# A change to a kernel

A Trainium2 kernel in raw Bass. Each change is traced through the code before it is run; then its result is given, and at the end why.

## The inputs

From the reference program:

~~~python
kernel_name = 'mk_conv_preact_d1_conv_nchw512_015b0d'
_drawn_inputs = setup_inputs
def setup_inputs(seed: int = 0):
    np.random.seed(seed)
    _w = jnp.asarray
    def _rec_inputs():
        import jax
        import jax.numpy as jnp
        _gk = jax.random.key(seed)
        x = -0.0001732 + 1 * jax.random.normal(jax.random.fold_in(_gk, 1), (4, 512, 48, 48), jnp.float32)
        return x
    x = _rec_inputs()
    def _L0_conv_setup():
        import jax, jax.numpy as jnp
        import numpy as np
        HEADS = 8
        key = jax.random.key(seed)
        ks = jax.random.split(key, 6)
        b, c, w, h = (4, 512, 48, 48)
        qc, vc = (512, 512)
        s = 1.0 / np.sqrt(c)
        return {'x': jax.random.normal(ks[0], (b, c, w, h), dtype=jnp.float32), 'Wq': jax.random.normal(ks[1], (qc, c), dtype=jnp.float32) * s, 'Wk': jax.random.normal(ks[2], (qc, c), dtype=jnp.float32) * s, 'Wv': jax.random.normal(ks[3], (vc, c), dtype=jnp.float32) * s, 'Wsc': jax.random.normal(ks[4], (vc, c), dtype=jnp.float32) * s, 'gamma': jax.random.normal(ks[5], (1, vc, 1, 1), dtype=jnp.float32)}
    _L0_conv_all = _L0_conv_setup()
    _L0_conv_in = {k: v for k, v in _L0_conv_all.items() if k in ('Wq', 'Wk', 'Wv', 'Wsc', 'gamma', )}
    del _L0_conv_all
    return {
        "x": x,
        "L0_conv_Wq": _L0_conv_in["Wq"],
        "L0_conv_Wk": _L0_conv_in["Wk"],
        "L0_conv_Wv": _L0_conv_in["Wv"],
        "L0_conv_Wsc": _L0_conv_in["Wsc"],
        "L0_conv_gamma": _L0_conv_in["gamma"],
    }
def setup_inputs(seed=0):
    import zlib
    import numpy as np
    out = dict(_drawn_inputs(seed))
    spreads = {}
    factors = {}
    for name, (base, spread) in spreads.items():
        noise = np.random.default_rng([zlib.crc32(name.encode()), seed]).standard_normal(out[name].shape)
        drawn = base * np.exp(spread * noise) if base else spread * noise
        out[name] = jnp.asarray(drawn.astype(out[name].dtype))
    for name, factor in factors.items():
        out[name] = (out[name] * factor).astype(out[name].dtype)
    return out
~~~

## The kernel

This version passes the check below. Parts that the changes do not touch are left out, as marked.

~~~python
from contextlib import ExitStack
import concourse.bass as bass
from concourse import mybir
F32 = mybir.dt.float32
F16 = mybir.dt.float16
BF16 = mybir.dt.bfloat16
ALU = mybir.AluOpType
ACT = mybir.ActivationFunctionType
AX = mybir.AxisListType
P = 128
BATCH, C, N = 4, 512, 48 * 48
HEADS = 8
D = C // HEADS
CT = C // P
BLOCKS = HEADS // 2
CH = 384
NCH = N // CH
QT = CH // P
MT = N // P
V1 = 2 * D + 1
# ... lines 21 to 27 stand in the diff
QS = 8.0
# ... lines 29 to 38 stand in the diff
        def sb(name, shape, dt):
            return ctx.enter_context(nc.sbuf_tensor(name, shape, dt))
        def sem(name):
            return ctx.enter_context(nc.semaphore(name))
        QK = sb("QK", [P, 2, 2, 4, N], F16)
        QH, KH, QB, KB = (QK[:, :, :, i, :] for i in range(4))
        V = sb("V", [P, MT, HEADS * V1], F16)
        xh = sb("xh", [P, CT, N], F16)
        xl = sb("xl", [P, CT, N], F16)
        WT = sb("WT", [P, 4, 2, CT, C], F16)
        PE32 = sb("PE32", [P, PB, PAIR], F32)
        PLO = sb("PLO", [P, PB, PAIR], F16)
        xr = sb("xr", [P, N], F32)
        gx = sb("gx", [P, CT, CH], F32)
        attn = sb("attn", [P, N], F32)
        Oe = sb("Oe", [P, 2, QT, V1], F32)
        gam = sb("gam", [P, C], F32)
        identf = sb("identf", [P, P], F32)
        identh = sb("identh", [P, P], F16)
# ... lines 58 to 61 left out
        c16 = sb("c16", [P, 4 * MT], F16)
        cT = sb("cT", [4 * MT, P], F16)
        rc = sb("rc", [P, 2, QT, 1], F32)
        stat = sb("stat", [P, CT, NCH * 6], F32)
        mv = sb("mv", [P, CT, 2], F32)
        gn = sb("gn", [P, 11, CT], F32)
        gn_mean, gn_dev, gn_sq, gn_var, gn_ve, gn_root, gn_r, gn_a, gn_b, gn_rstd, gn_bias = (
            gn[:, i, :] for i in range(11))
# ... lines 70 to 77 stand in the diff
        s_wld = sem("s_wld")
        s_gam = sem("s_gam")
        s_d = sem("s_d")
        s_hi = sem("s_hi")
        s_dfree = sem("s_dfree")
        s_score = sem("s_score")
        s_exp = sem("s_exp")
# ... lines 85 to 87 left out
        s_mx = sem("s_mx")
        s_mxf = sem("s_mxf")
        s_oe = sem("s_oe")
        s_rc = sem("s_rc")
        s_pool = sem("s_pool")
        s_post = sem("s_post")
        s_cc = sem("s_cc")
        s_ct = sem("s_ct")
# ... lines 96 to 101 stand in the diff
        s_gh = sem("s_gh")
        s_gno = sem("s_gno")
# ... lines 104 to 109 stand in the diff
        s_gs = sem("s_gs")
        s_ld = [sem(f"s_ld{i}") for i in range(3)]
        s_add = sem("s_add")
        s_st = [sem(f"s_st{i}") for i in range(3)]
        block = ctx.enter_context(nc.Block())
        class At:
# ... lines 116 to 122 stand in the diff
                self.gn = self.gn + b
                self.ring = self.ring + b * (BLOCKS + 4)
                self.qk = self.qk + b * BLOCKS
                self.mxblk = self.mxblk + b * BLOCKS
# ... lines 127 to 143 stand in the diff
                    inside = "" if last else ("", "stats", "norm", "")[j]
                    do.attend(at, b, j, following, inside)
# ... lines 146 to 150 left out
                    if inside == "stats":
                        do.root(at)
# ... lines 153 to 161 stand in the diff
                a = At()
                a.d, a.hi, a.blk, a.gs, a.gn = at.d, at.hi, at.blk, at.gs, at.gn
                a.ring, a.qk, a.mxblk = at.ring, at.qk, at.mxblk
                return a.goto_body(b)
# ... lines 166 to 171 stand in the diff
                chunk(c, False)
# ... lines 173 to 178 stand in the diff
                if inside == "norm":
                    at.gn += 1
        @block.sync
        def _(sp):
            class Do(Phases):
                def weights(self, at):
                    for i, w in enumerate((wq, wk, wv, wsc)):
                        dst = wnat[i // 2][:, (i % 2) * CT * C:(i % 2 + 1) * CT * C]
# ... lines 187 to 235 stand in the diff
                            for h in range(2):
                                hp = slice(h * D, (h + 1) * D)
                                for lane, to, parts in ((0, 0, slice(1, 3)),
                                                        (0, 2, slice(1, 4, 2)),
# ... lines 240 to 250 stand in the diff
                    sp.wait_ge(s_ct, at.mxblk)
                    for h in range(2):
                        for r in range(2):
# ... lines 254 to 263 stand in the diff
                        self.stats(at, b + 1)
                    if inside == "norm":
# ... lines 266 to 279 left out
        def _(pe):
            def claim(at, exps=True):
                if exps and not (isinstance(at.blk, int) and at.blk == 0):
                    pe.wait_ge(s_exp, exps_before(at))
                pe.wait_ge(s_dfree, at.d)
                pe.sem_inc(s_phase, 1)
            def three(dst, terms):
                n = 0
                for lhs, rhs in terms:
                    last = pe.matmul(dst, lhs, rhs, start=n == 0, stop=n == len(terms) - 1)
                    n += 1
                return last
            PARTS3 = [(0, 0), (0, 1), (1, 0)]
            xp = (xh, xl)
            class Do(Phases):
                def weights(self, at):
                    pe.wait_ge(s_const, 5)
                    pe.wait_ge(s_wld, 64)
                    for w in range(4):
                        wn = wnat[w // 2][:, (w % 2) * CT * C:(w % 2 + 1) * CT * C].rearrange(
                            "p (t c) -> p t c", t=CT)
                        for t in range(CT):
                            n = w * CT + t
                            if n >= 2:
                                pe.wait_ge(s_dfree, n - 1)
                            for o in range(CT):
                                last = pe.transpose(SL[n % 2][:, 0, o * P:(o + 1) * P],
                                                    wn[:, o, t * P:(t + 1) * P], identf[:, :])
# ... lines 308 to 314 stand in the diff
                    pe.wait_ge(s_gv, 3 * at.gs - 2)
                    pe.matmul(SL[0][:, 0, 0:CT], gmat[:, :], mv[:, :, 0], start=True, stop=True).then_inc(s_d, 1)
# ... lines 317 to 389 stand in the diff
                        pe.wait_ge(s_pack[u], PACK * (NCH // 2) * at.qk)
                    pe.wait_ge(s_crow, 64 * at.mxblk)
                    claim(at, exps=False)
                    def weigh(q, kk, first=False):
# ... lines 394 to 408 left out
                        last.then_inc(s_pfree, 1)
                    def chunk(c, first):
# ... lines 411 to 421 stand in the diff
                                                 QB[0:D + 2, par, h, bass.ds(c * CH, CH)],
                                                 start=False, stop=True)
                            last.then_inc(s_score, 1)
                            if k >= 2:
                                weigh(q, k - 2, first)
                            elif not first:
                                weigh(q - 1, MT + k - 2)
# ... lines 429 to 450 left out
        def _(act):
            class Do(Phases):
                def weights(self, at):
                    for n in range(U_W):
                        act.wait_ge(s_d, n + 1)
                        act.activation(WT[:, n // CT, 0, n % CT, :], SL[n % 2][:, 0, :], ACT.Copy,
# ... lines 457 to 463 stand in the diff
                    act.activation(gn_root, gn_ve, ACT.Sqrt).then_inc(s_gs, 1)
# ... lines 465 to 517 stand in the diff
                        act.activation(Oe[:, :, :, :],
                                       OB[:, :, 0:QT * OW].rearrange("p h (i x) -> p h i x", x=OW)[:, :, :, 0:V1],
                                       ACT.Copy).then_inc(s_oe, 1)
                    def chunk(c, first):
                        q = at.blk * NCH + c
                        for k in range(MT):
                            if k == 2 and not first:
                                evacuate(q - 1)
                            act.wait_ge(s_score, q * MT + k + 1)
                            if not (first and k < PB):
                                act.wait_ge(s_pfree, q * MT + k - PB + 1)
                            act.activation(PE32[:, k % PB, :].rearrange("p (h n) -> p h n", h=2),
                                           SL[k % 2][:, :, 0:CH], ACT.Exp, scale=1.0 / SS).then_inc(s_exp, 1)
                            if k == 6 and inside == "norm":
                                self.norm_piece(at.gn, c)
# ... lines 533 to 541 left out
        @block.vector
# ... lines 543 to 549 stand in the diff
                    for n in range(U_W):
                        dve.wait_ge(s_hi, n + 1)
                        nc.vector.scalar_tensor_tensor(
                            out=WT[:, n // CT, 1, n % CT, :], in0=SL[n % 2][:, 0, :], scalar=WS,
# ... lines 554 to 571 stand in the diff
                    def link(ins):
# ... lines 573 to 575 left out
                    dve.wait_ge(s_gst, NCH * at.gs)
# ... lines 577 to 594 left out
                    nc.vector.tensor_scalar(gn_bias, gn_b, -1.0, None, ALU.mult).then_inc(s_rstd, 1)
# ... lines 596 to 652 stand in the diff
                    nc.vector.tensor_scalar(c16[:, 0:2 * MT], cmx[:, :], -1.0 / ONE, None, ALU.mult).then_inc(s_cc, 1)
                    dve.wait_ge(s_cc, n + 2)
                    nc.vector.scalar_tensor_tensor(out=c16[:, 2 * MT:], in0=cmx[:, :], scalar=-1.0 / ONE,
# ... lines 656 to 668 stand in the diff
                        nc.vector.tensor_tensor(
                            PLO[:, k % PB, 0:SHARE], PE32[:, k % PB, 0:SHARE],
                            PE32[:, k % PB, 0:SHARE].bitcast(BF16)[:, 1:2 * SHARE:2],
                            ALU.subtract).then_inc(s_rest, 1)
                    def chunk(c, first):
# ... lines 674 to 680 stand in the diff
                                split(q - 1, MT - 1)
                            if k == 4 and not first:
                                invert(q - 1)
                            if k == 9 and inside == "stats":
                                self.stats_piece(at.gs, c)
# ... lines 686 to 706 left out
        def _(pool):
            class Do(Phases):
                def weights(self, at):
# ... lines 710 to 715 stand in the diff
                        nc.gpsimd.affine_select(out=m[:, :], in_=m[:, :], compare_op=ALU.not_equal, fill=1.0,
# ... lines 717 to 723 left out
                    nc.gpsimd.affine_select(out=g, in_=g, compare_op=ALU.is_ge, fill=0.0, base=GROUP - 1,
                                            pattern=[[GROUP, P // GROUP], [0, GROUP]], channel_multiplier=-1
# ... lines 726 to 732 stand in the diff
                def norm_piece(self, g, c):
                    pool.wait_ge(s_gh, NCH * g + c + 1)
# ... lines 735 to 760 stand in the diff
                        step = 4 + 2 * q
                        sums = Oe[:, :, :, 0:D]
                        pool.wait_ge(s_oe, q + 1)
                        nc.gpsimd.tensor_tensor(sums, sums, Oe[:, :, :, D:2 * D], ALU.add).then_inc(s_pool, 1)
# ... lines 765 to 774 left out
                    def chunk(c, first):
                        q = at.blk * NCH + c
                        for k in range(MT):
                            pool.wait_ge(s_exp, q * MT + k + 1)
                            nc.gpsimd.tensor_tensor(
                                PLO[:, k % PB, SHARE:], PE32[:, k % PB, SHARE:],
                                PE32[:, k % PB, SHARE:].bitcast(BF16)[:, 1:2 * (PAIR - SHARE):2],
                                ALU.subtract).then_inc(s_restp, 1)
                            if k == 8 and not first:
                                weigh_by(q - 1, c - 1)
                            if k == 14 and inside == "norm":
                                self.norm_piece(at.gn, c)
# ... lines 787 to 814 left out
~~~

## The check

Each version is built for the chip and then run in the instruction-level simulator with its race detector on. The run must end, and the outputs must be finite and agree with the reference within bounds. A version can fail by a data race, a semaphore race, a deadlock, NaN or inf, wrong values, a read of memory that it has not written, or a refusal by the build. The simulator fills memory that was never written with NaN and refuses most reads of bytes that still belong to an earlier tile.

## Change 1, to the kernel above

~~~diff
--- before.py
+++ after.py
@@ -21,7 +21,7 @@
 OW = V1 + 1
 PB = 3
 PAIR = 2 * CH
-PARTS = N // PAIR
+PARTS = N // CH
 GROUP = C // 32
 EPS = 1e-5
 WS = 64.0
@@ -29,10 +29,13 @@
 ONE = 256.0
 SS = QS * QS
 UNITS = NCH * MT
+TOPS = 2 * UNITS
 PACK = 6 * 16
-SHARE = 512
+SHARE = 384
 G4 = CT * CH
-U_W, U_GN, U_SC, U_V, U_QK, U_SHIFT, U_FIN = 4 * CT, 2, CT * 3, MT, NCH, 1, 3
+U_W, U_GN, U_SC, U_V, U_QK, U_FIN = 4 * CT, 2, CT * 3, MT, NCH, 3
+OPEN_TOPS = (range(0, 7), range(7, 14), range(14, 21), range(21, 29), range(29, 36))
+Q_PARTS = ((0, 1), (1, NCH // 2))
 def build(nc, x, wq, wk, wv, wsc, gamma, out):
     ctx = ExitStack()
     with ctx:
@@ -70,8 +73,9 @@
         SL = [ctx.enter_context(nc.psum_tensor(f"SL{i}", [P, 2, 512], F32)) for i in range(2)]
         MX = ctx.enter_context(nc.psum_tensor("MX", [P, 2, 512], F32))
         OB = ctx.enter_context(nc.psum_tensor("OB", [P, 2, 512], F32))
-        stage = PE32[:, :, :].rearrange("p a n -> p (a n)")[:, 0:2 * PAIR].bitcast(F16).rearrange(
+        stage = gx[:, :, :].rearrange("p t n -> p (t n)").bitcast(F16).rearrange(
             "p (s a n) -> p s a n", s=2, a=4)
+        gx3 = (gx[:, :, :], *(t[:, 0:G4].rearrange("p (t n) -> p t n", t=CT) for t in (xr, attn)))
         wnat = [t[:, :, :].rearrange("p t n -> p (t n)").bitcast(F32) for t in (xh, xl)]
         xrc = xr[:, :].rearrange("p (s n) -> p s n", s=3)
         s_const = sem("s_const")
@@ -96,6 +100,9 @@
         s_crow = sem("s_crow")
         s_pack = [sem(f"s_pack{i}") for i in range(2)]
         s_qk = sem("s_qk")
+        s_sh = sem("s_sh")
+        s_g0 = [sem(f"s_g0{i}") for i in range(3)]
+        s_gl = sem("s_gl")
         s_gx = sem("s_gx")
         s_gst = sem("s_gst")
         s_gt = sem("s_gt")
@@ -104,6 +111,7 @@
         s_rstd = sem("s_rstd")
         s_gv = sem("s_gv")
         s_mark = sem("s_mark")
+        s_spmark = sem("s_spmark")
         s_phase = sem("s_phase")
         s_gn0 = sem("s_gn0")
         s_gn = sem("s_gn")
@@ -116,7 +124,7 @@
             def __init__(self):
                 self.d = self.hi = self.blk = self.gs = self.gn = self.ring = self.qk = self.mxblk = 0
             def goto_body(self, b):
-                self.d = self.d + b * (U_GN + U_SC + U_V + BLOCKS * (U_QK + U_SHIFT + U_FIN))
+                self.d = self.d + b * (U_GN + U_SC + U_V + BLOCKS * (U_QK + U_FIN))
                 self.hi = self.hi + b * (U_V + BLOCKS * U_QK)
                 self.blk = self.blk + b * BLOCKS
                 self.gs = self.gs + b
@@ -127,17 +135,17 @@
                 return self
         def program(eng, do):
             at = At()
-            do.stats(at)
+            do.open_stats(at)
             do.weights(at)
             do.root(at)
-            do.norm(at)
-            do.shortcut(at, 0)
-            do.values(at)
-            do.qk(at, 0)
-            do.maxima(at)
+            do.open_norm(at)
+            do.qk(at, 0, 0)
+            do.qk(at, 0, 1)
+            do.opening(at)
             do.shift_parts(at)
-            do.qk(at, 1)
+            do.qk(at, 1, 0)
             do.shift(at, 0)
+            do.qk(at, 1, 1)
             def body(b, at, last):
                 for j in range(BLOCKS):
                     following = not last or j + 1 < BLOCKS
@@ -153,9 +161,11 @@
                     if j == BLOCKS - 1 and not last:
                         do.values(at)
                     if not last or j + 2 < BLOCKS:
-                        do.qk(at, (j + 2) % BLOCKS)
+                        do.qk(at, (j + 2) % BLOCKS, 0)
                     if following:
                         do.shift(at, (j + 1) % 2)
+                    if not last or j + 2 < BLOCKS:
+                        do.qk(at, (j + 2) % BLOCKS, 1)
                     if inside != "norm":
                         do.finish(at, b, j)
             def placed(b):
@@ -166,6 +176,13 @@
             with eng.Fori(0, BATCH - 1) as b:
                 body(b, placed(b), False)
             body(BATCH - 1, placed(BATCH - 1), True)
+        def pairs(eng, part, chunks):
+            lo, hi = Q_PARTS[part]
+            if hi - lo == 1:
+                chunks(lo, 0)
+            else:
+                with eng.Fori(lo, hi) as a:
+                    chunks(a, lo)
         def attend_chunks(eng, chunk):
             chunk(0, True)
             with eng.Fori(1, NCH) as c:
@@ -173,6 +190,16 @@
         def exps_before(at):
             return at.blk * UNITS
         class Phases:
+            def qk_done(self, at, part):
+                lo, hi = Q_PARTS[part]
+                at.d += 2 * (hi - lo)
+                at.hi += 2 * (hi - lo)
+                at.qk += part
+            def opened(self, at):
+                at.d += U_SC + U_V
+                at.hi += U_V
+                at.ring += CT
+                at.mxblk += 1
             def inside(self, at, inside):
                 if inside == "stats":
                     at.gs += 1
@@ -187,49 +214,74 @@
                         sp.dma_start(dst.rearrange("p (t c) -> p t c", t=CT),
                                      w.rearrange("(t p) c -> p t c", p=P)).then_inc(s_wld, 16)
                     sp.dma_start(gam[:, :], gamma.partition_broadcast(P)).then_inc(s_gam, 16)
-                def pieces(self, b, g, done, before):
-                    if not (isinstance(before[1], int) and before[1] == 0):
-                        sp.wait_ge(*before)
+                def pieces(self, b, done, before):
                     rows = x[bass.ds(b * C, C), :].rearrange("(t p) n -> p t n", p=P)
-                    def chunk(c, first):
-                        if not first:
-                            sp.wait_ge(done, NCH * g + c)
+                    with sp.Fori(0, NCH) as c:
+                        sp.wait_ge(done, before + c)
                         sp.dma_start(gx[:, :, :], rows[:, :, bass.ds(c * CH, CH)]).then_inc(s_gx, 16)
-                    attend_chunks(sp, chunk)
-                def stats(self, at, b=0):
-                    self.pieces(b, at.gs, s_gst, (s_gno, NCH * at.gs))
+                def open_stats(self, at):
+                    rows = x[0:C, :].rearrange("(t p) n -> p t n", p=P)
+                    for c in range(NCH):
+                        if c >= 3:
+                            sp.wait_ge(s_gst, c - 2)
+                        sp.dma_start(gx3[c % 3], rows[:, :, c * CH:(c + 1) * CH]).then_inc(s_g0[c % 3], 16)
                     at.gs += 1
+                def open_norm(self, at):
+                    rows = x[0:C, :].rearrange("(t p) n -> p t n", p=P)
+                    for c in range(NCH):
+                        if c < 3:
+                            sp.wait_ge(s_gst, NCH - 2 + c)
+                        else:
+                            sp.wait_ge(s_gl, c - 2)
+                        sp.dma_start(gx3[c % 3], rows[:, :, c * CH:(c + 1) * CH]).then_inc(s_g0[c % 3], 16)
+                    at.gn += 1
+                def stage_packed(self, at):
+                    for u in range(2):
+                        sp.wait_ge(s_pack[u], PACK * (NCH // 2) * at.qk)
+                    sp.sem_inc(s_spmark, 1)
+                def stats(self, at, b):
+                    self.stage_packed(at)
+                    self.pieces(b, s_gst, NCH * at.gs)
+                    at.gs += 1
+                def norm(self, at, b):
+                    self.stage_packed(at)
+                    self.pieces(b, s_gno, NCH * (at.gn - 1) + 1)
+                    at.gn += 1
                 def root(self, at):
                     at.d += U_GN
-                def norm(self, at, b=0):
-                    self.pieces(b, at.gn, s_gno, (s_gst, NCH * (at.gn + 1)))
-                    at.gn += 1
                 def piece(self, at, n):
                     if isinstance(at.ring, int) and at.ring + n // 3 == 0:
                         return
                     sp.wait_ge(s_st[n % 3], 16 * (at.ring + n // 3))
                 def shortcut(self, at, b):
+                    xv, ov = (t[bass.ds(b * C, C), :].rearrange("(a r p) n -> p a r n", p=P, r=2)
+                              for t in (x, out))
                     def load(n):
                         self.piece(at, n)
-                        sp.dma_start(xrc[:, n % 3, :], x[bass.ds(b * C + (n // 3) * P, P),
-                                     (n % 3) * PAIR:(n % 3 + 1) * PAIR]).then_inc(s_ld[n % 3], 16)
+                        sp.dma_start(xrc[:, n % 3, :].rearrange("p (r n) -> p r n", r=2),
+                                     xv[:, n % 2, :, n // 2 * CH:(n // 2 + 1) * CH]).then_inc(s_ld[n % 3], 16)
                     for n in range(3):
                         load(n)
                     for n in range(U_SC):
                         sp.wait_ge(s_add, 3 * at.ring + n + 1)
-                        sp.dma_start(out[bass.ds(b * C + (n // 3) * P, P),
-                                     (n % 3) * PAIR:(n % 3 + 1) * PAIR], xrc[:, n % 3, :]
+                        sp.dma_start(ov[:, n % 2, :, n // 2 * CH:(n // 2 + 1) * CH],
+                                     xrc[:, n % 3, :].rearrange("p (r n) -> p r n", r=2)
                                      ).then_inc(s_st[n % 3], 16)
                         if n + 3 < U_SC:
                             load(n + 3)
                     at.ring += CT
                     at.d += U_SC
+                def opening(self, at):
+                    ring = at.ring
+                    self.shortcut(at, 0)
+                    at.ring, at.d = ring, at.d - U_SC
+                    self.opened(at)
                 def values(self, at):
                     at.d += U_V
                     at.hi += U_V
-                def qk(self, at, j):
+                def qk(self, at, j, part):
                     par = j % 2
-                    with sp.Fori(0, NCH // 2) as a:
+                    def chunks(a, lo):
                         for u in range(2):
                             q0 = a * PAIR + u * CH
                             sp.wait_ge(s_qk, at.qk * NCH + a * 2 + u + 1)
@@ -240,11 +292,8 @@
                                                         (D, 0, slice(0, 3, 2))):
                                     sp.dma_start(QK[lane:lane + D, par, h, to:to + 2, bass.ds(q0, CH)],
                                                  stage[hp, u, parts, :]).then_inc(s_pack[u], 16)
-                    at.qk += 1
-                    at.d += U_QK
-                    at.hi += U_QK
-                def maxima(self, at):
-                    at.mxblk += 1
+                    pairs(sp, part, chunks)
+                    self.qk_done(at, part)
                 def shift_parts(self, at):
                     pass
                 def shift(self, at, par):
@@ -254,10 +303,10 @@
                             row = (2 * r + h) * MT
                             sp.dma_start(QB[D + r:D + r + 1, par, h, :].rearrange("o (a n) -> o a n", n=P),
                                          cT[row:row + MT, :]).then_inc(s_crow, 16)
-                    at.d += U_SHIFT
                 def attend(self, at, b, j, following, inside):
+                    for s in range(3):
+                        sp.wait_ge(s_st[s], 16 * at.ring)
                     for n in range(3):
-                        self.piece(at, n)
                         sp.dma_start(xrc[:, n, :], out[bass.ds(b * C + j * P, P), n * PAIR:(n + 1) * PAIR]
                                      ).then_inc(s_ld[n], 16)
                     if inside == "stats":
@@ -308,7 +357,7 @@
                             last.then_inc(s_d, 1)
                     at.d += U_W
                     at.hi += U_W
-                def stats(self, at):
+                def open_stats(self, at):
                     at.gs += 1
                 def root(self, at):
                     claim(at)
@@ -317,73 +366,78 @@
                     pe.wait_ge(s_gv, 3 * at.gs - 1)
                     pe.matmul(SL[1][:, 0, 0:CT], gmat[:, :], gn_var, start=True, stop=True).then_inc(s_d, 1)
                     at.d += U_GN
-                def norm(self, at):
+                def open_norm(self, at):
                     at.gn += 1
+                def sum_shortcut(self, at, d, c, n):
+                    pe.wait_ge(s_dfree, d - 1)
+                    for u in range(2):
+                        o0 = (2 * n + u) * P
+                        last = three(SL[n][:, u, 0:CH], [
+                            (WT[:, 3, wp, t, o0:o0 + P], xp[p][:, t, bass.ds(c * CH, CH)])
+                            for t in range(CT) for wp, p in PARTS3])
+                    last.then_inc(s_d, 1)
+                def sum_values(self, at, d, m, u):
+                    pe.wait_ge(s_dfree, d - 1)
+                    three(OB[:, u, :], [
+                        (xp[p][:, t, bass.ds(m * P, P)], WT[:, 2, wp, t, :])
+                        for t in range(CT) for wp, p in PARTS3]).then_inc(s_d, 1)
                 def shortcut(self, at, b):
-                    pe.wait_ge(s_gno, NCH * at.gn)
+                    pe.wait_ge(s_gno, NCH * (at.gn - 1) + 1)
                     claim(at)
-                    with pe.Fori(0, CT // 2) as a:
-                        for n in range(6):
-                            pe.wait_ge(s_dfree, at.d + a * 6 + n - 1)
-                            for u in range(2):
-                                q0 = (n % 3) * PAIR + u * CH
-                                last = three(SL[n % 2][:, u, 0:CH], [
-                                    (WT[:, 3, wp, t, bass.ds(a * 2 * P + (n // 3) * P, P)],
-                                     xp[p][:, t, q0:q0 + CH]) for t in range(CT) for wp, p in PARTS3])
-                            last.then_inc(s_d, 1)
+                    with pe.Fori(0, NCH) as c:
+                        for n in range(2):
+                            self.sum_shortcut(at, at.d + 2 * c + n, c, n)
                     at.ring += CT
                     at.d += U_SC
                 def values(self, at):
                     claim(at)
                     with pe.Fori(0, MT // 2) as a:
                         for u in range(2):
-                            pe.wait_ge(s_dfree, at.d + a * 2 + u - 1)
-                            three(SL[u][:, 0, :], [
-                                (xp[p][:, t, bass.ds(a * 2 * P + u * P, P)], WT[:, 2, wp, t, :])
-                                for t in range(CT) for wp, p in PARTS3]).then_inc(s_d, 1)
+                            self.sum_values(at, at.d + a * 2 + u, a * 2 + u, u)
                     at.d += U_V
                     at.hi += U_V
-                def qk(self, at, j):
+                def opening(self, at):
+                    for u in range(2):
+                        pe.wait_ge(s_pack[u], PACK * (NCH // 2) * at.qk)
                     claim(at)
-                    with pe.Fori(0, NCH // 2) as a:
+                    def chunk(c, first):
+                        for n in range(5):
+                            for k in OPEN_TOPS[n]:
+                                self.top(0, c * 2 * MT, c, k, not (first and k < 2))
+                            if n < 3:
+                                self.sum_values(at, at.d + c * 5 + n, c * 3 + n, n % 2)
+                            else:
+                                self.sum_shortcut(at, at.d + c * 5 + n, c, n - 3)
+                    attend_chunks(pe, chunk)
+                    self.opened(at)
+                def qk(self, at, j, part):
+                    def chunks(a, lo):
                         for u in range(2):
-                            pe.wait_ge(s_dfree, at.d + a * 2 + u - 1)
+                            pe.wait_ge(s_dfree, at.d + (a - lo) * 2 + u - 1)
                             for w in range(2):
                                 last = three(SL[u][:, w, 0:CH], [
                                     (WT[:, w, wp, t, j * P:(j + 1) * P],
                                      xp[p][:, t, bass.ds(a * PAIR + u * CH, CH)])
                                     for t in range(CT) for wp, p in PARTS3])
                             last.then_inc(s_d, 1)
-                    at.qk += 1
-                    at.d += U_QK
-                    at.hi += U_QK
-                def top(self, dst, par, c, k):
+                    if part == 0:
+                        if isinstance(at.qk, int) and at.qk == 0:
+                            pe.wait_ge(s_gl, NCH)
+                        claim(at)
+                    pairs(pe, part, chunks)
+                    self.qk_done(at, part)
+                def top(self, par, n, c, k, wait=True):
                     i, h, t = k // (2 * PARTS), k // PARTS % 2, k % PARTS
-                    for u in range(2):
-                        k0 = t * PAIR + u * CH
-                        last = pe.matmul(dst[:, u, 0:CH], QH[:, par, h, bass.ds(c * CH + i * P, P)],
-                                         KH[:, par, h, k0:k0 + CH], start=True, stop=True)
-                    last.then_inc(s_mx, 1)
-                def maxima(self, at):
-                    for u in range(2):
-                        pe.wait_ge(s_pack[u], PACK * (NCH // 2) * at.qk)
-                    claim(at)
-                    def chunk(c, first):
-                        for k in range(MT):
-                            if not (first and k < 3):
-                                pe.wait_ge(s_mxf, c * MT + k - 2)
-                            self.top((MX, SL[0], SL[1])[k % 3], 0, c, k)
-                    attend_chunks(pe, chunk)
-                    pe.wait_ge(s_mxf, UNITS)
-                    at.mxblk += 1
+                    if wait:
+                        pe.wait_ge(s_mxf, n + k - 1)
+                    pe.matmul(MX[:, k % 2, 0:CH], QH[:, par, h, bass.ds(c * CH + i * P, P)],
+                              KH[:, par, h, t * CH:(t + 1) * CH], start=True, stop=True).then_inc(s_mx, 1)
                 def shift_parts(self, at):
                     pass
                 def shift(self, at, par):
-                    claim(at)
                     pe.wait_ge(s_cc, 3 * at.mxblk)
-                    pe.transpose(SL[0][0:4 * MT, 0, :].bitcast(F16)[:, 0:P], c16[:, :], identh[:, :]
-                                 ).then_inc(s_d, 1)
-                    at.d += U_SHIFT
+                    pe.transpose(MX[0:4 * MT, 0, :].bitcast(F16)[:, 0:P], c16[:, :], identh[:, :]
+                                 ).then_inc(s_sh, 1)
                 def attend(self, at, b, j, following, inside):
                     par = j % 2
                     for u in range(2):
@@ -411,11 +465,12 @@
                         q = at.blk * NCH + c
                         for k in range(MT):
                             if following:
-                                pe.wait_ge(s_mxf, (at.mxblk * NCH + c) * MT + k)
-                                self.top(MX, 1 - par, c, k)
+                                self.top(1 - par, (at.mxblk * NCH + c) * 2 * MT, c, 2 * k)
                             if not (first and k < 2):
                                 pe.wait_ge(s_exp, q * MT + k - 1)
                             for h in range(2):
+                                if following and h:
+                                    self.top(1 - par, (at.mxblk * NCH + c) * 2 * MT, c, 2 * k + 1)
                                 pe.matmul(SL[k % 2][:, h, 0:CH], KH[:, par, h, k * P:(k + 1) * P],
                                           QH[:, par, h, bass.ds(c * CH, CH)], start=True, stop=False)
                                 last = pe.matmul(SL[k % 2][:, h, 0:CH], KB[0:D + 2, par, h, k * P:(k + 1) * P],
@@ -457,7 +512,7 @@
                                        scale=WS).then_inc(s_hi, 1)
                     at.d += U_W
                     at.hi += U_W
-                def stats(self, at):
+                def open_stats(self, at):
                     at.gs += 1
                 def root(self, at):
                     act.wait_ge(s_gv, 3 * at.gs)
@@ -465,53 +520,57 @@
                     at.d += U_GN
                 def norm_piece(self, g, c):
                     act.wait_ge(s_rstd, g + 1)
-                    act.wait_ge(s_gx, 16 * (NCH * (2 * g + 1) + c + 1))
+                    act.wait_ge(s_gx, 16 * (NCH * (2 * g - 1) + c + 1))
                     for t in range(CT):
                         last = act.activation(gx[:, t, :], gx[:, t, :], ACT.Identity,
                                               bias=gn_bias[:, t:t + 1], scale=gn_rstd[:, t:t + 1])
                     last.then_inc(s_gt, 1)
                     act.wait_ge(s_gt, NCH * g + c + 1)
                     act.activation(xh[:, :, bass.ds(c * CH, CH)], gx[:, :, :], ACT.Copy).then_inc(s_gh, 1)
-                def norm(self, at):
-                    with act.Fori(0, NCH) as c:
-                        self.norm_piece(at.gn, c)
+                def open_norm(self, at):
+                    for c in range(NCH):
+                        act.wait_ge(s_gt, c + 1)
+                        act.activation(xh[:, :, c * CH:(c + 1) * CH], gx3[c % 3], ACT.Copy).then_inc(s_gh, 1)
                     at.gn += 1
                 def shortcut(self, at, b):
                     at.ring += CT
                     at.d += U_SC
+                def take_values(self, d, m, u):
+                    act.wait_ge(s_d, d + 1)
+                    vv = V[:, bass.ds(m, 1), :].rearrange("p a (h x) -> p (a h) x", x=V1)
+                    act.activation(vv[:, :, D:2 * D], OB[:, u, :].rearrange("p (h d) -> p h d", d=D),
+                                   ACT.Copy, scale=QS / WS).then_inc(s_hi, 1)
                 def values(self, at):
                     with act.Fori(0, MT // 2) as a:
                         for u in range(2):
-                            act.wait_ge(s_d, at.d + a * 2 + u + 1)
-                            vv = V[:, bass.ds(a * 2 + u, 1), :].rearrange("p a (h x) -> p (a h) x", x=V1)
-                            act.activation(vv[:, :, D:2 * D],
-                                           SL[u][:, 0, :].rearrange("p (h d) -> p h d", d=D),
-                                           ACT.Copy, scale=QS / WS).then_inc(s_hi, 1)
+                            self.take_values(at.d + a * 2 + u, a * 2 + u, u)
                     at.d += U_V
                     at.hi += U_V
-                def qk(self, at, j):
-                    def chunks(a):
+                def opening(self, at):
+                    with act.Fori(0, NCH) as c:
+                        for n in range(3):
+                            self.take_values(at.d + c * 5 + n, c * 3 + n, n % 2)
+                    self.opened(at)
+                def qk(self, at, j, part):
+                    def chunks(a, lo):
                         for u in range(2):
-                            act.wait_ge(s_d, at.d + a * 2 + u + 1)
+                            act.wait_ge(s_d, at.d + (a - lo) * 2 + u + 1)
                             if not (isinstance(a, int) and isinstance(at.qk, int) and a + at.qk == 0):
                                 act.wait_ge(s_pack[u], PACK * (NCH // 2 * at.qk + a))
                             act.activation(stage[:, u, 1:3, :], SL[u][:, :, 0:CH],
                                            ACT.Copy, scale=QS / WS).then_inc(s_hi, 1)
-                    chunks(0)
-                    with act.Fori(1, NCH // 2) as a:
-                        chunks(a)
-                    at.qk += 1
-                    at.d += U_QK
-                    at.hi += U_QK
-                def maxima(self, at):
-                    at.mxblk += 1
+                    if part == 0 and isinstance(at.qk, int) and at.qk == 0:
+                        act.wait_ge(s_gl, NCH)
+                    if part == 0 and not isinstance(at.qk, int):
+                        act.wait_ge(s_gno, NCH * (at.gn - 1) + 1)
+                        act.wait_ge(s_gst, NCH * at.gs)
+                    pairs(act, part, chunks)
+                    self.qk_done(at, part)
                 def shift_parts(self, at):
                     pass
                 def shift(self, at, par):
-                    at.d += U_SHIFT
+                    pass
                 def attend(self, at, b, j, following, inside):
-                    for u in range(2):
-                        act.wait_ge(s_pack[u], PACK * (NCH // 2) * at.qk)
                     def evacuate(q):
                         act.wait_ge(s_pfree, (q + 1) * MT)
                         act.wait_ge(s_post, q + 1)
@@ -543,7 +602,6 @@
         def _(dve):
             class Do(Phases):
                 def weights(self, at):
-                    nc.vector.memset(gn[:, :, :], 0.0).then_inc(s_gn0, 1)
                     nc.vector.memset(QK[D:D + 2, :, :, 3, :], ONE).then_inc(s_const, 1)
                     nc.vector.memset(V[:, :, :].rearrange("p a (h x) -> p (a h) x", x=V1)[:, :, 2 * D:V1],
                                      1.0).then_inc(s_const, 1)
@@ -554,18 +612,22 @@
                             in1=WT[:, n // CT, 0, n % CT, :], op0=ALU.mult, op1=ALU.subtract
                             ).then_inc(s_dfree, 1)
                     dve.wait_ge(s_gam, 16)
-                    dve.wait_ge(s_gn0, 1)
                     nc.vector.tensor_scalar(gam[:, :], gam[:, :], 1.0 / QS, None, ALU.mult).then_inc(s_const, 1)
                     at.d += U_W
                     at.hi += U_W
                 def stats_piece(self, g, c):
-                    dve.wait_ge(s_gx, 16 * (2 * NCH * g + c + 1))
+                    dve.wait_ge(s_gx, 16 * (2 * NCH * (g - 1) + c + 1))
                     for t in range(CT):
                         last = nc.vector.bn_stats(stat[:, t, bass.ds(c * 6, 6)], gx[:, t, :])
                     last.then_inc(s_gst, 1)
-                def stats(self, at):
-                    with dve.Fori(0, NCH) as c:
-                        self.stats_piece(at.gs, c)
+                def open_stats(self, at):
+                    nc.vector.memset(gn[:, :, :], 0.0).then_inc(s_gn0, 1)
+                    for c in range(NCH):
+                        dve.wait_ge(s_g0[c % 3], 16 * (c // 3 + 1))
+                        for t in range(CT):
+                            last = nc.vector.bn_stats(stat[:, t, c * 6:c * 6 + 6], gx3[c % 3][:, t, :])
+                        last.then_inc(s_gst, 1)
+                    dve.wait_ge(s_gn0, 1)
                     at.gs += 1
                 def root(self, at):
                     steps = [(at.gs - 1) * 9]
@@ -596,57 +658,81 @@
                     dve.wait_ge(s_rstd, at.gs)
                     dve.sem_inc(s_dfree, 2)
                     at.d += U_GN
-                def norm(self, at):
+                def open_norm(self, at):
+                    def scale(c):
+                        dve.wait_ge(s_g0[c % 3], 16 * (2 + c // 3 + 1))
+                        for t in range(CT):
+                            last = nc.vector.tensor_scalar(
+                                gx3[c % 3][:, t, :], gx3[c % 3][:, t, :], gn_mean[:, t:t + 1],
+                                gn_rstd[:, t:t + 1], ALU.subtract, ALU.mult)
+                        last.then_inc(s_gt, 1)
+                    scale(0)
+                    for c in range(NCH):
+                        if c + 1 < NCH:
+                            scale(c + 1)
+                        dve.wait_ge(s_gh, c + 1)
+                        nc.vector.tensor_tensor(xl[:, :, c * CH:(c + 1) * CH], gx3[c % 3],
+                                                xh[:, :, c * CH:(c + 1) * CH], ALU.subtract).then_inc(s_gl, 1)
                     at.gn += 1
+                def add_shortcut(self, d, ring, a, n):
+                    dve.wait_ge(s_ld[n % 3], 16 * (ring + a * 2 + n // 3 + 1))
+                    dve.wait_ge(s_d, d + 1)
+                    piece = xrc[:, n % 3, :].rearrange("p (u n) -> p u n", u=2)
+                    nc.vector.scalar_tensor_tensor(
+                        out=piece, in0=SL[n % 2][:, :, 0:CH], scalar=1.0 / WS, in1=piece,
+                        op0=ALU.mult, op1=ALU.add).then_inc(s_add, 1)
+                    dve.wait_ge(s_add, 3 * ring + a * 6 + n + 1)
+                    dve.sem_inc(s_dfree, 1)
+                def rest_values(self, hi, m, u):
+                    dve.wait_ge(s_hi, hi + 1)
+                    vv = V[:, bass.ds(m, 1), :].rearrange("p a (h x) -> p (a h) x", x=V1)
+                    nc.vector.scalar_tensor_tensor(
+                        out=vv[:, :, 0:D], in0=OB[:, u, :].rearrange("p (h d) -> p h d", d=D),
+                        scalar=QS / WS, in1=vv[:, :, D:2 * D], op0=ALU.mult, op1=ALU.subtract
+                        ).then_inc(s_dfree, 1)
                 def shortcut(self, at, b):
-                    with dve.Fori(0, CT // 2) as a:
+                    with dve.Fori(0, 2) as a:
                         for n in range(6):
-                            dve.wait_ge(s_ld[n % 3], 16 * (at.ring + a * 2 + n // 3 + 1))
-                            dve.wait_ge(s_d, at.d + a * 6 + n + 1)
-                            piece = xrc[:, n % 3, :].rearrange("p (u n) -> p u n", u=2)
-                            nc.vector.scalar_tensor_tensor(
-                                out=piece, in0=SL[n % 2][:, :, 0:CH], scalar=1.0 / WS, in1=piece,
-                                op0=ALU.mult, op1=ALU.add).then_inc(s_add, 1)
-                            dve.wait_ge(s_add, 3 * at.ring + a * 6 + n + 1)
-                            dve.sem_inc(s_dfree, 1)
+                            self.add_shortcut(at.d + a * 6 + n, at.ring, a, n)
                     at.ring += CT
                     at.d += U_SC
                 def values(self, at):
                     with dve.Fori(0, MT // 2) as a:
                         for u in range(2):
-                            dve.wait_ge(s_hi, at.hi + a * 2 + u + 1)
-                            vv = V[:, bass.ds(a * 2 + u, 1), :].rearrange("p a (h x) -> p (a h) x", x=V1)
-                            nc.vector.scalar_tensor_tensor(
-                                out=vv[:, :, 0:D], in0=SL[u][:, 0, :].rearrange("p (h d) -> p h d", d=D),
-                                scalar=QS / WS, in1=vv[:, :, D:2 * D], op0=ALU.mult, op1=ALU.subtract
-                                ).then_inc(s_dfree, 1)
+                            self.rest_values(at.hi + a * 2 + u, a * 2 + u, u)
                     at.d += U_V
                     at.hi += U_V
-                def qk(self, at, j):
-                    with dve.Fori(0, NCH // 2) as a:
+                def opening(self, at):
+                    with dve.Fori(0, 2) as a:
+                        for e in range(3):
+                            c = a * 3 + e
+                            for n in range(5):
+                                for k in OPEN_TOPS[n]:
+                                    self.top(c * 2 * MT, c, k)
+                                if n < 3:
+                                    self.rest_values(at.hi + c * 3 + n, c * 3 + n, n % 2)
+                                else:
+                                    self.add_shortcut(at.d + c * 5 + n, at.ring, a, 2 * e + n - 3)
+                    self.opened(at)
+                def qk(self, at, j, part):
+                    def chunks(a, lo):
                         for u in range(2):
-                            dve.wait_ge(s_hi, at.hi + a * 2 + u + 1)
+                            dve.wait_ge(s_hi, at.hi + (a - lo) * 2 + u + 1)
                             nc.vector.scalar_tensor_tensor(
                                 out=stage[:, u, 0:4:3, :], in0=SL[u][:, :, 0:CH], scalar=QS / WS,
                                 in1=stage[:, u, 1:3, :], op0=ALU.mult, op1=ALU.subtract).then_inc(s_qk, 1)
                             dve.wait_ge(s_qk, at.qk * NCH + a * 2 + u + 1)
                             dve.sem_inc(s_dfree, 1)
-                    at.qk += 1
-                    at.d += U_QK
-                    at.hi += U_QK
-                def top(self, src, n, c, k):
+                    pairs(dve, part, chunks)
+                    self.qk_done(at, part)
+                def top(self, n, c, k):
                     i, h, t = k // (2 * PARTS), k // PARTS % 2, k % PARTS
                     dve.wait_ge(s_mx, n + k + 1)
                     nc.vector.tensor_reduce(mx3[:, h, bass.ds(c * QT * PARTS + i * PARTS + t, 1)],
-                                            src[:, :, 0:CH], AX.XY, ALU.max).then_inc(s_mxf, 1)
-                def maxima(self, at):
-                    with dve.Fori(0, NCH) as c:
-                        for k in range(MT):
-                            self.top((MX, SL[0], SL[1])[k % 3], c * MT, c, k)
-                    at.mxblk += 1
+                                            MX[:, k % 2, 0:CH], AX.X, ALU.max).then_inc(s_mxf, 1)
                 def shift_parts(self, at):
                     n = 3 * (at.mxblk - 1)
-                    dve.wait_ge(s_mxf, at.mxblk * UNITS)
+                    dve.wait_ge(s_mxf, at.mxblk * TOPS)
                     nc.vector.tensor_reduce(cmx[:, :], mx3[:, :, :].rearrange("p h (m t) -> p (h m) t", t=PARTS),
                                             AX.X, ALU.max).then_inc(s_cc, 1)
                     dve.wait_ge(s_cc, n + 1)
@@ -656,13 +742,10 @@
                                                    in1=c16[:, 0:2 * MT], op0=ALU.mult, op1=ALU.subtract
                                                    ).then_inc(s_cc, 1)
                 def shift(self, at, par):
-                    dve.wait_ge(s_d, at.d + 1)
+                    dve.wait_ge(s_sh, at.mxblk)
                     if not (isinstance(at.mxblk, int) and at.mxblk == 1):
                         dve.wait_ge(s_crow, 64 * (at.mxblk - 1))
-                    nc.vector.tensor_copy(cT[:, :], SL[0][0:4 * MT, 0, :].bitcast(F16)[:, 0:P]).then_inc(s_ct, 1)
-                    dve.wait_ge(s_ct, at.mxblk)
-                    dve.sem_inc(s_dfree, 1)
-                    at.d += U_SHIFT
+                    nc.vector.tensor_copy(cT[:, :], MX[0:4 * MT, 0, :].bitcast(F16)[:, 0:P]).then_inc(s_ct, 1)
                 def attend(self, at, b, j, following, inside):
                     def split(q, k):
                         dve.wait_ge(s_exp, q * MT + k + 1)
@@ -674,7 +757,8 @@
                         q = at.blk * NCH + c
                         for k in range(MT):
                             if following:
-                                self.top(MX, (at.mxblk * NCH + c) * MT, c, k)
+                                self.top((at.mxblk * NCH + c) * 2 * MT, c, 2 * k)
+                                self.top((at.mxblk * NCH + c) * 2 * MT, c, 2 * k + 1)
                             if k:
                                 split(q, k - 1)
                             elif not first:
@@ -710,6 +794,7 @@
                     nc.gpsimd.memset(identf[:, :], 0.0).then_inc(s_pool, 1)
                     nc.gpsimd.memset(identh[:, :], 0.0).then_inc(s_pool, 1)
                     nc.gpsimd.memset(rc[:, :, :, :], 0.0).then_inc(s_post, 1)
+                    nc.gpsimd.memset(Oe[:, :, :, :], 0.0).then_inc(s_gno, 1)
                     nc.gpsimd.memset(gmat[:, :], 1.0 / GROUP).then_inc(s_pool, 1)
                     pool.wait_ge(s_pool, 3)
                     for m in (identf, identh):
@@ -726,7 +811,7 @@
                                             ).then_inc(s_const, 1)
                     at.d += U_W
                     at.hi += U_W
-                def stats(self, at):
+                def open_stats(self, at):
                     at.gs += 1
                 def root(self, at):
                     at.d += U_GN
@@ -735,26 +820,22 @@
                     pool.sem_inc(s_mark, 1)
                     nc.gpsimd.tensor_tensor(xl[:, :, bass.ds(c * CH, CH)], gx[:, :, :],
                                             xh[:, :, bass.ds(c * CH, CH)], ALU.subtract).then_inc(s_gno, 1)
-                def norm(self, at):
-                    with pool.Fori(0, NCH) as c:
-                        self.norm_piece(at.gn, c)
+                def open_norm(self, at):
                     at.gn += 1
+                def opening(self, at):
+                    self.opened(at)
                 def shortcut(self, at, b):
                     at.ring += CT
                     at.d += U_SC
                 def values(self, at):
                     at.d += U_V
                     at.hi += U_V
-                def qk(self, at, j):
-                    at.qk += 1
-                    at.d += U_QK
-                    at.hi += U_QK
-                def maxima(self, at):
-                    at.mxblk += 1
+                def qk(self, at, j, part):
+                    self.qk_done(at, part)
                 def shift_parts(self, at):
                     pass
                 def shift(self, at, par):
-                    at.d += U_SHIFT
+                    pass
                 def attend(self, at, b, j, following, inside):
                     pool.wait_ge(s_d, at.d)
                     def weigh_by(q, c):
~~~

### Trace

**Step 1. Hunks in order.**
- Constants: `PARTS` 3 to 6, `TOPS` = 216, `SHARE` 512 to 384, `U_SHIFT` gone, `OPEN_TOPS`, `Q_PARTS` new.
- `stage` moves from PE32 to gx; `gx3` views gx, xr, attn. New semaphores `s_sh`, `s_g0`, `s_gl`, `s_spmark`.
- `program`: `open_stats`, `open_norm`, `opening`; `qk` split in two around `shift`.
- Sync: three-buffer loads, `stage_packed`, shortcut pieces re-cut by column, attend waits all `s_st`.
- PE: tops use one MX bank each; values write OB; shift writes MX without a claim.
- ACT: values read OB; waits on `s_gno`, `s_gst` before stage; the `s_pack` wait in attend goes.
- DVE: opening normalisation, single-bank reduces, values from OB.
- Pool: an Oe memset increments `s_gno`; opening norm removed.

**Step 2. Space and shapes.** gx holds 4*384*4 = 6144 bytes, or 3072 F16 elements, and `s=2, a=4` by 384 is 3072. `gx3` needs 1536 F32 and xr, attn hold 2304. The printed tensors sum to about 226 000 bytes; mx3's declaration is left out, and if sized by PARTS it grows 2*18*3*4 = 432 bytes. That leaves about 2.8 KiB below the 229 376 active bytes, from which the DMA scratch and the left-out tensors' remaining bytes still have to come. PSUM stays at eight banks. `SHARE` 384 ends Pool's bitcast slice at 768, in range.

**Step 3. Opening loads.** Can a reload land on a buffer still being read? Stats c=3 waits `s_gst` 1, after piece 0. Norm c=0,1,2 wait `s_gst` 4, 5, 6, the last readers of the three buffers. Norm c=3 waits `s_gl` 1, raised after DVE's subtraction, itself behind `s_gh` from ACT. `s_g0[c%3]` reaches 16, 32, 48, 64, matching `16 * (2 + c // 3 + 1)`. DVE's read of its own scaled piece goes through `s_gt`, ACT, `s_gh`. These waits close the question.

**Step 4. Stage in gx.** The first stage write on ACT waits `s_gl` 6. In the Fori body, `at.qk` is not an int, so ACT waits `s_gno` at `NCH*(gn-1)+1` and `s_gst` at `NCH*gs`. For gs=2 after stats that is 12; for gn=2 after norm it is 7, one memset plus six pieces. In reverse, `stage_packed` waits both `s_pack` counts before gx is reloaded. The last body has int `at.qk` but neither stats nor norm, and the loop already waited. The `s_gx` targets are 16*(c+1) for stats with g=1 and 16*(6+c+1) for norm, as issued. No hole here.

**Step 5. Split qk.** Part 0 has a=0, adds 2 to d; part 1 has a=1,2, adds 4. PE in part 1 waits `at.d + (a-lo)*2 + u - 1`, two units back on the same SL tensor. Shift no longer adds a unit, so the sequence is continuous, and `goto_body` dropped U_SHIFT too. `s_qk` uses absolute a and an unchanged `at.qk` until part 1 ends. Counts agree.

**Step 6. MX banks.** Top k writes bank k%2 after `s_mxf >= n+k-1`, so top k-2 is reduced. First attend trip, mxblk=1: n=216, k=0 waits 215; a middle trip c=3, k=17 waits 216+108+16; the last, c=5, k=35, waits 216+180+34. Shift also uses bank 0: it waits `s_cc` 3*mxblk, after every reduce. Does the next top overwrite it before DVE copies? PE's attend waits `s_crow` 64*mxblk, and those DMAs follow `s_ct`. That line settles it.

**Step 7. Opening interleave.** Groups of 7, 7, 7, 8, 7 tops make 36 per chunk. Units per chunk are V0, V1, V2, S0, S1. V2 on OB bank 0 waits dfree covering V0; the next chunk's V0 waits through S0, hence V2. DVE walks the same order, so no cycle forms. Shortcut piece 2c+n matches Sync's `n%2`, `n//2` and DVE's `2*e+n-3`; s_ld and s_add counts agree for a=0 and a=1.

**Step 8. Removed ACT wait.** Without `s_pack`, can the first exps overwrite PE32 early? The alias is gone, and ACT's evacuate waits `s_pfree` `(q+1)*MT`, covering the previous block's readers provided the last chunk is evacuated by ACT at attend's end, which is left out. The new Oe memset comes before the gmat memset whose `s_pool` gates the selects and `s_const` 5, ahead of any ACT write of Oe.

**Step 9. Values in OB inside the body.** At j=3 of a non-last batch, values follow attend directly, apart from `shift_parts`, which is `pass` on PE; finish(3) comes after. What orders the first values matmul behind the reading of the attention accumulator? The reader is ACT:
`act.wait_ge(s_pfree, (q + 1) * MT)`, then `act.activation(Oe[:, :, :, :], OB[:, :, 0:QT * OW]...).then_inc(s_oe, 1)`.
For the block's last chunk this starts only after PE's final weigh. PE's values then run `claim(at)`: `s_exp >= blk*UNITS`, already met since the final weigh needed that exp, and `s_dfree >= at.d`, whose units all precede this attend. `sum_values` waits only `s_dfree >= d-1`, weaker still. It then writes `OB[:, u, :]` with start=True, u=0 then 1, the banks ACT is to read.

**Step 10. Can another line close it?** `s_oe` appears in no printed PE wait on this path. ACT's `take_values` is queued behind evacuate, but this orders ACT, not PE's first write; unit 1 needs only dfree through at.d, so both banks may be overwritten unguarded. Before the change values wrote SL, for which `s_exp` was the right guard. The `first` argument of weigh hints that `s_oe` is skipped on a block's first chunk, with finish supplying the order there; finish stands after values at j=3. PE's weigh body and attend tail are left out, so a tail wait on `s_oe` cannot be excluded, but the earlier design had no need of one. The Trainium skill's PSUM page says a TensorE write and a ScalarE read of one bank and quadrant at once raise a collision.

**Step 11. Weighing.** Loads, stage, MX, qk and opening close by quoted lines. The one open access is the body's values write to OB against ACT's last evacuation: on the printed lines nothing orders them, so the race detector should meet it at the end of batch 0. Wrong values would be its consequence, met later. The forecast is a data race, with doubt owed to the unseen attend tail.

Verdict before the run: it fails with a data race (chance of passing: 40 in 100).

### Result

The version failed with a data race.

~~~text
PsumBankConflict: PSUM bank conflict (core 0): Activation READ(OB) and the earlier PE WRITE(OB) both use PSUM bank 6, partitions 0-31, and nothing orders them: the earlier instruction is PE instruction #9634 and engine Activation is only synchronized with PE instructions through #9630.
Prior Instruction I-7991 :  PE Matmult out=[dt.float32@OB_set:[[1024, 128], [1, 512]]] in=[dt.float16@WT_set+8704:[[16384, 128], [1, 512]], dt.float16@xh_set:R[PE_tmp_7989][[9216, 128], [1, 128]]] start_tensor_calc=False stop_tensor_calc=False tile_size=(128, 128) tile_position=(0, 0) 
Current Instruction I-13769 : ACT Activation wait:S[s_post]>=R[Activation_tmp_13763] out=[dt.float32@Oe_set:[[774, 128], [1, 774]]] in=[dt.float32@OB_set:[[1024, 128], [512, 2], [130, 3], [1, 129]], 0, 1, 0] func=ActivationFunctionType.Copy  update:S[s_oe]++1
~~~

## Trying a fix

Steps 9 and 10 found this fault. PE instruction #9634, I-7991, is an OB matmul of `sum_values`; I-13769 is the activation into Oe in `evacuate`, and Activation knows PE only through #9630. PE needs a wait for the block's last `s_oe` before values; `opening` follows no attention and needs none.

~~~diff
--- before.py
+++ after.py
@@ -391,4 +391,5 @@
                     at.d += U_SC
                 def values(self, at):
+                    pe.wait_ge(s_oe, at.blk * NCH)
                     claim(at)
                     with pe.Fori(0, MT // 2) as a:
~~~

Each chunk's evacuation raises `s_oe` once, so `at.blk * NCH` includes the last one if `at.blk` has advanced by then, as the claim's exp count requires. `evacuate` is local to ACT's attend, so it precedes `take_values` and no cycle should form. DVE's reads of OB are covered by the next claim's `s_dfree`. The risks are the left-out attend tail and a later fault that the first one hid. Chance of passing: 82 in 100.

The patched version passed the check.

The pass confirms that the wait on `s_oe` orders the values matmuls after ACT's last evacuation and closes no cycle; the patched version was not run on a chip. It cures the fault. The overlap that it removes, of PE's first values product with that evacuation, is the fault itself. That `at.blk` has advanced before `values` rested on left-out lines, as the forecast's "if" allows.

## Why change 1 failed

The rule comes from the message and the Trainium skill's PSUM page: two engines' accesses to one bank and quadrant need an order. Before the change the values product went to `SL`, whose last reader in the attention is the exp that `s_exp` counts. A chip could be harmed: for accesses that meet, the page gives a collision error and wrong read data, and the restarted product can destroy the accumulator before it is read (not run).

The trace in hindsight. The cause is the real one. Step 9 decided it by testing each wait before the values write against ACT's evacuation of `OB`.

Step 9's "follow attend directly" and step 10's doubt about the attend tail rested on left-out lines; the result settles that no hidden wait orders this pair. Step 8's proviso about the last evacuation also rested on them; the patched version passes with no fault reported there. The trace named no second fault, and the run of the patched version showed none.

To carry over. When a product moves to another PSUM tensor, list the last accesses that other engines make to that tensor in the preceding phase, and check that the writer's waits order it after each of them, directly or through a chain of other waits; waits that guarded the old tensor may not cover them.
